# A change to a kernel

A Trainium2 kernel in raw Bass. Each change is traced through the code before it is run; then its result is given, and at the end why.

## The inputs

From the reference program:

~~~python
kernel_name = 'mk_gnn_resnorm_d4_gnn_r32_d0b686'
~~~

The reference program's inputs, by name, type and shape:

~~~text
x: float32 [3125, 256]
src: int32 [50000]
dst: int32 [50000]
edge_attr_3: float32 [50000, 3]
edge_weight: float32 [50000]
L0_gnn_weight: float32 [512, 256]
L0_gnn_bias: float32 [256]
L1_gnn_W: float32 [256, 256]
L1_gnn_a_src: float32 [8, 32]
L1_gnn_a_dst: float32 [8, 32]
L1_gnn_edge_W: float32 [256, 3]
L1_gnn_edge_b: float32 [256]
L1_gnn_bias: float32 [256]
L2_gnn_W_gcn: float32 [256, 64]
L2_gnn_b_gcn: float32 [64]
L2_gnn_g0: float32 [64]
L2_gnn_beta0: float32 [64]
L2_gnn_W1: float32 [64, 256]
L2_gnn_a_src1: float32 [4, 64]
L2_gnn_a_dst1: float32 [4, 64]
L2_gnn_b1: float32 [256]
L2_gnn_g1: float32 [256]
L2_gnn_beta1: float32 [256]
L2_gnn_W2: float32 [256, 256]
L2_gnn_a_src2: float32 [4, 64]
L2_gnn_a_dst2: float32 [4, 64]
L2_gnn_b2: float32 [256]
L2_gnn_g2: float32 [256]
L2_gnn_beta2: float32 [256]
L3_gnn_l0_w1: float32 [256, 256]
L3_gnn_l0_b1: float32 [256]
L3_gnn_l0_g1: float32 [256]
L3_gnn_l0_be1: float32 [256]
L3_gnn_l0_w2: float32 [256, 256]
L3_gnn_l0_b2: float32 [256]
L3_gnn_l0_g2: float32 [256]
L3_gnn_l0_be2: float32 [256]
L3_gnn_l1_w1: float32 [256, 256]
L3_gnn_l1_b1: float32 [256]
L3_gnn_l1_g1: float32 [256]
L3_gnn_l1_be1: float32 [256]
L3_gnn_l1_w2: float32 [256, 256]
L3_gnn_l1_b2: float32 [256]
L3_gnn_l1_g2: float32 [256]
L3_gnn_l1_be2: float32 [256]
L3_gnn_l2_w1: float32 [256, 256]
L3_gnn_l2_b1: float32 [256]
L3_gnn_l2_g1: float32 [256]
L3_gnn_l2_be1: float32 [256]
L3_gnn_l2_w2: float32 [256, 256]
L3_gnn_l2_b2: float32 [256]
~~~

## The kernel

This version passes the check below. Parts that the changes do not touch are left out, as marked.

~~~python
from contextlib import ExitStack
import concourse.bass as bass
from concourse import mybir
P = 128
N = 3125
NT = 25
NP = NT * P
E = 50000
ET = 392
EB, EQ = 4, 98
S = ET + NT - 1
SB, SQ = 4, 104
UN, HU = 16, 8
AU = 32
RING = 4
CW = 512
NC = 7
SEQ = [NC - 1] + list(range(NC - 1))
CARRY = NC * CW - ET + 1
PAD_ROW = CARRY - 1
CB = NP // P - 1
CT = 4
HOLD, GRP = 8, 5
AROW = NT * CW
ACELLS = NC * P * AROW
EDGES_T = (E + P - 1) // P
D = 256
GW = 272
DC = D // P
BIG = 1.0e30
LN_EPS = 1e-5
BN_EPS = 1e-5
L0U, L0H = 16, 4
L0N = L0U // L0H
L0IT = S // L0U
L0K = S // L0H
QU = 4
AK = 2 * 32 + 3 * 4
TRASH = NP
NACC = 4
NODE_CHUNKS = [(c * 512, min(512, NP - c * 512)) for c in range((NP + 511) // 512)]
BN_CHUNKS = [(c * 512, min(512, N - c * 512)) for c in range((N + 511) // 512)]
F32 = mybir.dt.float32
I32 = mybir.dt.int32
BF16 = mybir.dt.bfloat16
ALU = mybir.AluOpType
ACT = mybir.ActivationFunctionType
AX = mybir.AxisListType
ROWS = ["L0_gnn_bias", "L1_gnn_a_src", "L1_gnn_a_dst", "L1_gnn_bias", "L2_gnn_a_src1", "L2_gnn_a_dst1", "L2_gnn_b1",
        "L2_gnn_a_src2", "L2_gnn_a_dst2", "L2_gnn_b2", "L3_gnn_l2_b2", "L2_gnn_b_gcn"]
COLS = ["L2_gnn_g1", "L2_gnn_beta1", "L2_gnn_g2", "L2_gnn_beta2"] + [
    f"L3_gnn_l{l}_{v}" for l in range(3) for v in ("b1", "g1", "be1", "b2", "g2", "be2") if l < 2 or v in ("b1", "g1", "be1")
] + ["L2_gnn_g0", "L2_gnn_beta0"]
def build(nc, a):
    with ExitStack() as ctx:
        def sb(name, shape, dt=F32):
            return ctx.enter_context(nc.sbuf_tensor(name, shape, dt))
        def sem(name):
            return ctx.enter_context(nc.semaphore(name))
        def dram(name, shape, dt=F32):
            return nc.dram_tensor(name, shape, dt).ap()
        shared_sb = sb("shared_sb", [P, UN * GW + 2 * NP])
        slots = shared_sb[:, 0:AU * GW].rearrange("p (u w) -> p u w", u=AU)
        cols = shared_sb[:, UN * GW:UN * GW + 2 * NP].rearrange("p (c n) -> p c n", c=2)
        resid = sb("resid", [P, NT, D])
# ... lines 66 to 93 left out
        before = sb("before", [P, P])
        ones = sb("ones", [P, P])
        idx_a = sb("idx_a", [P, AU], I32)
        idx_b = sb("idx_b", [P, L0U], I32)
        small = sb("small", [P, NT, 8])
# ... lines 99 to 155 left out
        eq = l0[:, 0:2 * L0H * P].rearrange("p (u e) -> p u e", u=2 * L0H)
        msg = l0[:, 1024:1024 + L0U * D].rearrange("p (u e) -> p u e", u=L0U)
        cnt = l0[:, 5632:5632 + L0H]
        l0d = l0[:, 5640:5640 + L0H]
# ... lines 160 to 163 left out
        def edge_rows(j):
            return flat_k[0:EQ, j * EB * P:(j + 1) * EB * P].rearrange("p (b e) -> p b e", b=EB)
        adj_d, adj_s, adj_c, adj_p, adj_n = [edge_rows(j).bitcast(I32) for j in range(5)]
        adj_row, adj_m, adj_t = edge_rows(5), edge_rows(6), edge_rows(7)
# ... lines 168 to 180 left out
        flat_al = score_sb[:, NT * GW:NT * GW + S * 8]
        flat_pk = score_sb[:, NT * GW + S * 8:NT * GW + 2 * S * 8]
        h_gcn = flat_al[:, 0:NT * 3 * 32].bitcast(BF16).rearrange("p (t m d) -> p t m d", t=NT, m=3)
        rest_gcn = flat_pk[:, 0:NT * 64].rearrange("p (t d) -> p t d", t=NT)
        c_gcn = flat_pk[:, 1600:1600 + CT * 64].rearrange("p (k d) -> p k d", k=CT)
        cb_gcn = flat_pk[:, 1856:1856 + CT * 3 * 32].bitcast(BF16).rearrange("p (k m d) -> p k m d", k=CT, m=3)
        folded = flat_pk[:, 2496:2496 + 2 * D].rearrange("p (c d) -> p c d", c=2)
        crest_gcn = flat_pk[:, 2240:2240 + CT * 64].rearrange("p (k d) -> p k d", k=CT)
        h_gin = shared_sb[:, 0:NT * 3 * D // 2].bitcast(BF16).rearrange("p (t m d) -> p t m d", t=NT, m=3)
        c_gin = shared_sb[:, NT * 3 * D // 2:NT * 3 * D // 2 + 2 * CW].rearrange("p (c w) -> p c w", c=2)
        cb_gin = score_sb[:, 10240:10240 + CT * 3 * D // 2].bitcast(BF16).rearrange("p (k m d) -> p k m d", k=CT, m=3)
        rest_gin = score_sb[:, 11776:11776 + 4 * D].rearrange("p (r d) -> p r d", r=4)
        ps = ctx.enter_context(nc.psum_tensor("ps", [P, 8, 512], F32))
        table = [dram(f"table{k}", (NP, D)) for k in range(3)]
        t_adj = dram("t_adj", (ACELLS, 1), BF16)
        t_key = dram("t_key", (S, P))
        t_hi = dram("t_hi", (S, P), BF16)
        t_drel = dram("t_drel", (S, P), BF16)
        t_src = dram("t_src", (S, P))
        t_neigh = [dram(f"t_neigh{k}", (NP + P, D)) for k in range(NACC)]
        t_attr = dram("t_attr", (S, 12 * P), BF16)
        gath = [sem(f"gath{h}") for h in range(AU // HU)]
        wide_in = [sem(f"wide_in{q}") for q in range(UN // QU)]
        src_in = [sem(f"src_in{h}") for h in range(2)]
        wide0_in = [sem(f"wide0_in{h}") for h in range(2)]
        idx_ready = sem("idx_ready")
        msg_ready = sem("msg_ready")
        oh_ready = sem("oh_ready")
        step_mm = sem("step_mm")
        step_acc = sem("step_acc")
        w_ready = sem("w_ready")
        dv = sem("dv")
        scat = [sem(f"scat{k}") for k in range(NACC)]
        attr_in = [sem(f"attr_in{h}") for h in range(2)]
        key_in = [sem(f"key_in{h}") for h in range(2)]
        adj_in = [sem(f"adj_in{r}") for r in range(HOLD)]
        adj_used = sem("adj_used")
        adj_scat = sem("adj_scat")
        def runs(end, *names):
            return [(n + end, c) for n, c in names]
        def by_layer(name, *counts):
            return [(f"{name}{k}", c) for k, c in enumerate(counts)]
        turns = [(n, NT) for n in ("l0n", "x1", "x2", "gcnt", "gatt1", "gatt2", "l2r", "x3", "gint0", "gint1")]
        dense = ("gcn", "gin0", "gin1", "gin2")
        parts = [(f"{c}{n}", 1 if c else (5 if n == "gcn" else NT)) for n in dense for c in ("", "c")]
        products = [(n, NT) for n in ("l0", "l1", "gcn", "gat1", "gat2", "gin_last")]
        gin = [(n, 2 * len(NODE_CHUNKS)) for n in ("gin_mm1_0", "gin_mm2_0", "gin_mm1_1", "gin_mm2_1", "gin_mm1_2")]
        norms = [(n, 1) for n in ("gcn", "gat1", "gat2", "gin0a", "gin0b", "gin1a", "gin1b", "gin2a")]
        rooted = [(n, 1) for n in ("ln0", "deg", "ln1", "bn_gcn", "bn_gat1", "bn_gat2", "ln2", "bn_gin0a", "bn_gin0b",
                                   "bn_gin1a", "bn_gin1b", "bn_gin2a", "ln3")]
        shared = [runs("_tp", *turns), runs("_ev", *turns), runs("_mm", *products), runs("_ev", *products),
                  gin, runs("_ev", *gin), [("var_" + n, c) for n, c in rooted], [("std_" + n, c) for n, c in rooted],
                  [("bnsc_" + n, c) for n, c in norms],
                  by_layer("al_t", 8, 4, 4), by_layer("scan_f", 8, 4, 4), by_layer("scan_r", 8, 4, 4), by_layer("peak_t", 8, 4, 4),
                  by_layer("peak_ev", 8, 4, 4), by_layer("ends", 2, 2, 2), by_layer("carried", 2, 2, 2), by_layer("carry_t", 2, 2, 2),
                  by_layer("segs_done", 1, 1, 1), by_layer("lrelu", 1, 1, 1), by_layer("alpha_sub", 1, 1, 1), by_layer("exp", 1, 1, 1),
                  by_layer("scores", 1, 1, 1), by_layer("ln", 1, 1, 1, 1), by_layer("gin_z", 1, 1, 1), by_layer("gin_h", 1, 1),
                  [(f"elu_neg{k}", 2) for k in (1, 2)], [(f"elu_exp{k}", 2) for k in (1, 2)],
                  [(f"{n}{k}", 1) for k in (1, 2) for n in ("gat_in", "self_sub", "gat_out")] + [("elu2", 1)],
                  [("self_w1", 1), ("self_w2", 1)],
                  [("p0_" + n, c) for n, c in parts], [("rest_" + n, c) for n, c in parts],
                  [("p1_" + n, c) for n, c in parts], [("split_" + n, c) for n, c in parts],
                  [("carry_ev_" + n, 1) for n in dense], [("carry_tp_" + n, 1) for n in dense[1:]],
                  [("ends_" + n, NC) for n in dense], [("agg_mm_" + n, NC) for n in dense], [("agg_ev_" + n, NC) for n in dense]]
        stage = {}
        for group in shared:
            base, signal = 0, sem("s_" + group[0][0])
            for name, n in group:
                stage[name] = (signal, base)
                base += n
        def done(name):
            if name not in stage:
                stage[name] = (sem("s_" + name), 0)
            return stage[name][0]
        def count(name, n):
            return done(name), stage[name][1] + n
        block = ctx.enter_context(nc.Block())
        IDX = {n: i for i, n in enumerate(ROWS)}
        COL = {n: i for i, n in enumerate(COLS)}
        def gath_base(g):
            return 16 * HU * (S // AU) * g
        def row(name, w=D):
            return rows[:, IDX[name], 0:w]
        def vec(name, c, p=P):
            return vecs[0:p, COL[name], c:c + 1]
        roots = {f"ln{k}": (small[:, :, 0], small[:, :, 1]) for k in range(4)}
        roots["deg"] = (deg[:, :, 0], deg[:, :, 1])
        for n in ["gat1", "gat2"] + [f"gin{l}{w}" for l in range(3) for w in "ab"]:
            roots[f"bn_{n}"] = (bnsc[:, :, 2], bnsc[:, :, 3])
        roots["bn_gcn"] = (bnsc[0:64, 0:1, 2], bnsc[0:64, 0:1, 3])
        @block.sync
        def _(sp):
            def put(dst, src, s, **how):
                sp.dma_start(dst, src, **how).then_inc(s, 16)
            put(te_last_i[:, :, :], a["dst2"].rearrange("(b q) e -> q b e", b=EB)[:, :, P - 1:P], done("ld_last"), allow_slow_non_contiguous=True)
            put(adj_d, a["dst2"].rearrange("(b q) e -> q b e", b=EB), done("ld_adj"))
            put(adj_s, a["src2"].rearrange("(b q) e -> q b e", b=EB), done("ld_adj"))
            sp.wait_ge(*count("carry_set", 1))
            last_dst = a["dst2"].rearrange("(b q) e -> q b e", b=EB)[:, :, P - 1:P]
            put(prev_i[1:EQ, :].unsqueeze(2), last_dst[0:EQ - 1], done("ld_adj"), allow_slow_non_contiguous=True)
            put(prev_i[0:1, 1:EB].unsqueeze(2), last_dst[EQ - 1:EQ, 0:EB - 1], done("ld_adj"), allow_slow_non_contiguous=True)
            first = NP - CARRY
# ... lines 283 to 293 left out
            sp.wait_ge(*count("zeroed", 1))
            for k in range(NACC):
                for c in range((NP + P) // P):
                    put(t_neigh[k][c * P:(c + 1) * P, :], flat_a[:, 6400:6400 + D], done("zero_tab"))
# ... lines 298 to 307 left out
            def on_each(t, first, n):
                return t[bass.ds(first, n), :].rearrange("s e -> (s e)").unsqueeze(0).to_broadcast([P, n * P])
            sp.wait_ge(*count("key_out", 32))
            with sp.Fori(0, L0IT) as i:
                for q in range(L0N):
                    k, h = L0N * i + q, q % 2
                    sp.wait_ge(*count("key_used", k + 1))
                    sp.sem_inc(done("sp_go"), 1)
                    sp.dma_start(wide_key[:, h, :], on_each(t_key, i * L0U + q * L0H, L0H)).then_inc(key_in[h], 16)
                    sp.wait_ge(*count("l0_hot", k + 1))
                    sp.wait_ge(*count("l0_eq", k + 1))
                    sp.sem_inc(done("sp_go"), 1)
                    sp.dma_start(wide0[:, h, :], on_each(t_drel, i * L0U + q * L0H, L0H)).then_inc(wide0_in[h], 16)
                    sp.dma_start(wide_src[:, h, :], on_each(t_src, i * L0U + q * L0H, L0H)).then_inc(src_in[h], 16)
            for k in range(NACC):
                sp.wait_ge(*count("l0_scat_all", 1))
                if k >= 2:
                    sp.wait_ge(*count("l0_summed", k - 1))
                into = [flat_a[:, 0:NT * D], flat_h[:, 0:NT * D]][min(k, 1)] if k < 2 else flat_h[:, 0:NT * D]
                put(into.rearrange("p (t d) -> p t d", t=NT), t_neigh[k][0:NP, :].rearrange("(t p) d -> p t d", p=P), done(f"ld_neigh{k}"))
            for name, n in (("l0_pre", L0K + 2), ("l0_msg", L0K + 2), ("l0_sidx", L0K)):
                sp.wait_ge(*count(name, n))
            put(resid[:, :, :], a["x_pad"].rearrange("(t p) d -> p t d", p=P), done("ld_xrow"))
            sp.wait_ge(*count("l0_mm", NT))
            put(weights[:, 0:2, 0:D], a["L1_gnn_W"].rearrange("(c p) n -> p c n", p=P), done("ld_w1"))
            def put_table(k):
                sp.wait_ge(*count(["l1_ev", "gat1_ev", "gat2_ev"][k], NT))
                put(table[k].rearrange("(t p) d -> p t d", p=P), hrows[:, :, 0:D], done(f"table{k}"))
            def score_rows(k):
                sp.wait_ge(*(count("l0n_ev", NT), count("gcnt_ev", NT), count("gat_in2", 1))[k])
                with sp.Fori(0, S // UN) as i:
                    for q in range(UN // QU):
                        n = 4 * (S // UN) * k + 4 * i + q
                        sp.wait_ge(*count("hot_s", n + 1))
                        sp.sem_inc(done("sp_go"), 1)
                        if k > 0:
                            sp.wait_ge(*count("hot_t", n - S // QU + 1))
                            sp.sem_inc(done("sp_go"), 1)
                        for j, t in enumerate((t_hi, t_drel)):
                            sp.dma_start(wide[:, q, j, :], on_each(t, i * UN + q * QU, QU)).then_inc(wide_in[q], 16)
                        if k == 0:
                            sp.wait_ge(*count("scores0", 1))
                            sp.wait_ge(*count("enc_free", 4 * i + q + 1))
                            for b in range(3):
                                sp.dma_start(attr_c[32 * b:32 * b + 12, q % 2, :, :],
                                             t_attr.rearrange("s (r e) -> r s e", r=12)[:, bass.ds(i * UN + q * QU, QU), :]
                                             ).then_inc(attr_in[q % 2], 16)
            adj_view = t_adj.rearrange("(n p g w) o -> n g p (w o)", n=NC, p=P, g=NT // GRP)
            def ring_in(into, lap, first, last):
                for j in range(first, last):
                    at = lap * NC * GRP + j
                    if at >= HOLD:
                        sp.wait_ge(adj_used, at - HOLD + 1)
                    put(ring[into][:, at % HOLD, :, :].rearrange("p c w -> p (c w)"), adj_view[SEQ[j // GRP], j % GRP], adj_in[at % HOLD])
            put_table(0)
            score_rows(0)
            sp.wait_ge(*count("l1_mm", NT))
            put(weights[:, 2:4, 0:64], a["L2_gnn_W_gcn"].rearrange("(c p) n -> p c n", p=P), done("ld_gcn"))
            sp.wait_ge(*count("gcn_ev", NT))
            put(weights[0:64, 0, 0:D], a["L2_gnn_W1"], done("ld_gat1"))
            sp.wait_ge(adj_scat, 16 * EDGES_T)
            ring_in("gcn", 0, 0, NC * GRP)
            put_table(1)
            score_rows(1)
            sp.wait_ge(*count("gcn_mm", NT))
            put(weights[:, 2:4, 0:D], a["L2_gnn_W2"].rearrange("(c p) n -> p c n", p=P), done("ld_gat2"))
            put_table(2)
            score_rows(2)
            for l in range(3):
                if l == 0:
                    sp.wait_ge(*count("gat_out2", 1))
                ring_in("gin", 1 + l, 0, HOLD)
                if l == 0:
                    sp.wait_ge(*count("gat2_mm", NT))
                else:
                    sp.wait_ge(*count(f"gin_mm2_{l - 1}", 2 * len(NODE_CHUNKS)))
                put(weights[:, 0:2, 0:D], a[f"L3_gnn_l{l}_w1"].rearrange("(c p) n -> p c n", p=P), done(f"ld_gin{l}"))
                put(weights[:, 2:4, 0:D], a[f"L3_gnn_l{l}_w2"].rearrange("(c p) n -> p c n", p=P), done(f"ld_gin{l}"))
                ring_in("gin", 1 + l, HOLD, NC * GRP)
            sp.wait_ge(*count("ln3", 1))
            whole = N // P
            put(a["out"][0:whole * P, :].rearrange("(t p) d -> p t d", p=P), resid[:, 0:whole, :], done("out"))
# ... lines 390 to 392 left out
        def _(pool):
            pool.memset(carry_i[:, :], -100000)
            pool.memset(prev_i, -1).then_inc(done("carry_set"), 1)
            pool.memset(flat_a[:, 6400:6400 + D], 0.0).then_inc(done("zeroed"), 1)
            pool.iota(iota[:, :], [[1, CW]], 0, 0, allow_small_or_imprecise_dtypes=True).then_inc(done("iota"), 1)
            pool.iota(iota_p[:, :], [[0, 1]], 0, 1, allow_small_or_imprecise_dtypes=True).then_inc(done("iota"), 1)
            pool.memset(ones[:, :], 1.0).then_inc(done("iota"), 1)
            pool.wait_ge(*count("te", 1))
            for b in range(SB):
                at = bass.IndirectOffsetOnAxis(ap=te_i[:, b:b + 1], axis=0)
                pool.indirect_dma_start(key_i[:, b, :], None, a["dst2"], at).then_inc(done("key_rows"), 16)
                pool.indirect_dma_start(srow_i[:, b, :], None, a["src2"], at).then_inc(done("src_rows"), 16)
                pool.indirect_dma_start(ew_g[:, b, :], None, a["ew2"], at).then_inc(done("ew_rows"), 16)
                pool.indirect_dma_start(attr_g[:, b, :], None, a["attr"], at).then_inc(done("attr_rows"), 16)
            pool.sem_inc(done("hot_s"), UN // QU)
            pool.sem_inc(done("hot_t"), UN // QU)
            def l0_scatter(k, q, first=False):
                pool.wait_ge(*count("l0_evac", k + 3))
                pool.wait_ge(*count("l0_sidx", k + 1))
                for u in range(L0H):
                    if not first:
                        pool.wait_ge(scat[u], 16 * k)
                    pool.sem_inc(done("l0_prev" if u == L0H - 1 else "pool_go"), 1)
                    pool.indirect_dma_start(t_neigh[u], bass.IndirectOffsetOnAxis(ap=idx_b[:, q * L0H + u:q * L0H + u + 1], axis=0),
                                            msg[:, q * L0H + u, :], None, compute_op=ALU.add).then_inc(scat[u], 16)
            pool.sem_inc(done("l0_prev"), 3)
            pool.wait_ge(*count("zero_tab", 16 * NACC * (NT + 1)))
            l0_scatter(0, 0, first=True)
            with pool.Fori(0, L0IT - 1) as i:
                for q in range(1, L0N + 1):
                    l0_scatter(L0N * i + q, q % L0N)
            for q in range(1, L0N):
                l0_scatter(L0N * (L0IT - 1) + q, q)
            for u in range(L0H):
                pool.wait_ge(scat[u], 16 * L0K)
            pool.sem_inc(done("l0_scat_all"), 1)
            def one_hots(k):
                with pool.Fori(0, S // UN) as i:
                    for q in range(UN // QU):
                        n = 4 * (S // UN) * k + 4 * i + q
                        pool.wait_ge(wide_in[q], 32 * ((S // UN) * k + i + 1))
                        pool.wait_ge(*count("dst_mm", n + 1))
                        pool.sem_inc(done("pool_go"), 1)
                        pool.tensor_scalar(hot_b[:, q % 2, 1, :], wide[:, q, 1, :], iota_p[:, :], None, ALU.is_equal).then_inc(done("hot_t"), 1)
            def adjacency():
                pool.wait_ge(*count("adj_zero", 16 * NT))
                pool.wait_ge(*count("counts", 1))
                pool.wait_ge(*count("dst_mm", 3))
                pool.sem_inc(done("pool_go"), 1)
                for j in range(EDGES_T):
                    pool.indirect_dma_start(t_adj, bass.IndirectOffsetOnAxis(ap=adj_x[:, j:j + 1], axis=0), counts[:, j:j + 1],
                                            None).then_inc(adj_scat, 16)
            def carry_ends(name, ready):
                pool.wait_ge(*ready)
                for i, n in enumerate(SEQ):
                    if i >= 2:
                        pool.wait_ge(*count("agg_mm_" + name, i - 1))
                    pool.sem_inc(done("pool_go"), 1)
                    for k in range(CT):
                        last = pool.tensor_scalar(ends_at[:, i % 2, k, :], iota[:, :], carry_d[:, n, k:k + 1], None, ALU.is_equal)
                    last.then_inc(done("ends_" + name), 1)
            def gathers(g, tab, w, ready, n):
                pool.wait_ge(*count(ready, n))
                pool.wait_ge(*count("sc_dv", (UN // QU + 1) * (S // UN) * (g + 1)))
                with pool.Fori(0, S // AU) as i:
                    for h in range(AU // HU):
                        pool.wait_ge(idx_ready, (S // HU) * g + 4 * i + h + 1)
                        pool.sem_inc(done("pool_go"), 1)
                        for u in range(h * HU, h * HU + HU):
                            pool.indirect_dma_start(slots[:, u, 0:w], None, tab,
                                                    bass.IndirectOffsetOnAxis(ap=idx_a[:, u:u + 1], axis=0)).then_inc(gath[h], 16)
            adjacency()
            gathers(0, table[0], D, "table0", 16)
            carry_ends("gcn", (step_mm, AU + S))
            for k in (1, 2):
                one_hots(k)
                gathers(k, table[k], D, f"table{k}", 16)
            for l in range(3):
                carry_ends(f"gin{l}", (step_mm, AU + 3 * S) if l == 0 else count(f"agg_mm_gin{l - 1}", NC))
        @block.tensor
        def _(pe):
            pe.sem_inc(step_mm, AU)
            pe.sem_inc(done("l0_pre"), 2)
            pe.sem_inc(done("enc_free"), 2)
            pe.sem_inc(done("src_mm"), 2)
            pe.sem_inc(done("dst_mm"), 2)
            pe.sem_inc(done("l0_x"), 2)
            tn_regs = [pe.alloc_register(f"pe_tn{u}") for u in range(UN)]
            def tiles_of(first, n):
                pe.load(tn_regs[0:n], tn_i[0:1, bass.ds(first, n)])
                return [pe.snap(r, min_val=0, max_val=NT - 1) for r in tn_regs[0:n]]
            def turn(name, t_count, f_in, p_out, src, free_after, bank=0):
                for t in range(t_count):
                    if t >= 4:
                        pe.wait_ge(*count(name + "_ev", t - 3))
                    for c in range(max(1, f_in // P)):
                        w = min(f_in, P)
                        last = pe.transpose(ps[0:w, bank + t % 4, c * P:c * P + P], src(t, c), ident[:, :])
                    last.then_inc(done(name + "_tp"), 1)
# ... lines 492 to 514 left out
            def l0_x(k, h):
                at = tiles_of(k * L0H, L0H)
                pe.wait_ge(*count("l0_hot", k + 3))
                pe.wait_ge(*count("l0_msg", k + 1))
                for u in range(L0H):
                    mm = pe.matmul(ps[:, 2 * h + u // 2, (u % 2) * D:(u % 2) * D + D], hot_t0[:, h, u * P:(u + 1) * P],
                                   hrows[:, bass.ds(at[u], 1), 0:D], start=True, stop=True)
                mm.then_inc(done("l0_x"), 1)
            def l0_sums(k, h):
                pe.wait_ge(*count("l0_eq", k + 3))
                pe.wait_ge(*count("l0_msg", k + 3))
                pe.wait_ge(*count("l0_evac", k + 1))
                for u in range(L0H):
                    mm = pe.matmul(ps[:, 4 + 2 * h + u // 2, (u % 2) * D:(u % 2) * D + D], eq[:, h * L0H + u, :],
                                   slots[:, h * L0H + u, 0:D], start=True, stop=True)
                mm.then_inc(done("l0_pre"), 1)
            def l0_quarter(k, q):
                if q < L0N:
                    l0_x(k + 1, (q + 1) % 2)
                l0_sums(k, q % 2)
# ... lines 535 to 539 left out
            for q in range(L0N):
                l0_quarter(L0K - L0N + q, q if q < L0N - 1 else L0N + 1)
            pe.wait_ge(*count("l0_evac", L0K + 2))
            pe.wait_ge(*count("l0_summed", NACC - 1))
            turn("l0n", NT, D, P, lambda t, c: flat_a[:, t * D + c * P:t * D + c * P + P], 0)
            pe.wait_ge(*count("l0n_ev", NT))
            pe.wait_ge(*count("ld_x", 16))
# ... lines 547 to 556 left out
            def turn_resid(name, ready):
                pe.wait_ge(*count(ready, 1))
                turn(name, NT, D, P, lambda t, c: resid[:, t, c * P:c * P + P], 0)
                pe.wait_ge(*count(name + "_ev", NT))
            def node_rows(name, chunks, p, w, wait, n):
                pe.wait_ge(*count(wait, n))
                for t in range(NT):
                    if t >= 4:
                        pe.wait_ge(*count(name + "_ev", t - 3))
                    for j, c in enumerate(chunks):
                        mm = pe.matmul(ps[:, 4 + t % 4, 0:w], cols[0:p, j, t * P:(t + 1) * P], weights[0:p, c, 0:w],
                                       start=(j == 0), stop=(j == len(chunks) - 1))
                    mm.then_inc(done(name + "_mm"), 1)
                pe.wait_ge(*count(name + "_ev", NT))
            def look_up(k, H):
                pe.wait_ge(*count(f"scores{k}", 1))
                ahead = 2 if k == 0 else 1
                with pe.Fori(0, S // UN) as i:
                    at = tiles_of(i * UN, UN)
                    for q in range(UN // QU):
                        n = 4 * (S // UN) * k + 4 * i + q
# ... lines 578 to 597 left out
                        for j in range(QU):
                            hot = (hot_t if k == 0 else hot_b)[:, q % 2, 1, j * P:(j + 1) * P]
                            if k == 0:
                                mm = pe.matmul(ps[:, 4 + j, 0:GW], hot, hrows[:, bass.ds(at[q * QU + j], 1), :], start=True, stop=True)
                            else:
                                mm = pe.matmul(ps[:, 2 + q % 2, 24 * j:24 * j + 24], hot, dst_b[:, bass.ds(at[q * QU + j], 1), :, :],
                                               start=True, stop=True)
                        mm.then_inc(done("dst_mm"), 1)
                pe.wait_ge(*count("dst_used", 4 * (S // UN) * (k + 1) + 2))
            def max_segments(k, H):
                pe.wait_ge(*count(f"lrelu{k}", 1))
                for h in range(H):
# ... lines 610 to 613 left out
                    mm.then_inc(done(f"al_t{k}"), 1)
                for way, at in (("f", P - 1), ("r", 0)):
                    pe.wait_ge(*count(f"scan_{way}{k}", H))
                    for b in range(SB):
                        mm = pe.transpose(ps[0:H, 4, b * SQ:(b + 1) * SQ], segs[:, 0:H, b, at], ident[0:SQ, 0:SQ])
                    mm.then_inc(done(f"ends{k}"), 1)
                    pe.wait_ge(*count(f"carried{k}", 1 if way == "f" else 2))
# ... lines 621 to 631 left out
            def add_up(g, w):
                with pe.Fori(0, S // AU) as i:
                    for u in range(AU):
                        h = u // HU
                        if u % HU == 0:
                            pe.wait_ge(oh_ready, (S // HU) * g + 4 * i + h + 1)
                            pe.wait_ge(msg_ready, (S // HU) * g + 4 * i + h + 1)
                        pe.wait_ge(step_acc, S * g + AU * i + u + 1)
                        pe.matmul(ps[:, u % RING, 0:w], onehot[:, u % UN, :], slots[:, u, 0:w], start=True, stop=True).then_inc(step_mm, 1)
                pe.wait_ge(step_acc, S * (g + 1) + RING)
            def gcn_sum():
                def main(i):
                    if i >= 2:
                        pe.wait_ge(*count("agg_ev_gcn", i - 1))
                    for g in range(GRP):
                        at = GRP * i + g
                        pe.wait_ge(adj_in[at % HOLD], 16 * (at // HOLD + 1))
                        if i == 0:
                            pe.wait_ge(*count("split_gcn", g + 1))
# ... lines 651 to 656 left out
                def fold(i):
                    pe.wait_ge(*count("ends_gcn", i + 1))
                    pe.wait_ge(*count("split_cgcn", 1))
                    for v in range(1 if i == 0 else 4):
                        for k in range(CT):
                            mm = pe.matmul(ps[:, 4 * (i % 2) + v, 0:192], ends_at[:, i % 2, k, v * P:(v + 1) * P], cb_gcn[:, k, :, :],
                                           start=(i == 0 and k == 0), stop=(k == CT - 1))
                    mm.then_inc(done("agg_mm_gcn"), 1)
# ... lines 665 to 672 left out
            def gin_sum(l, turned):
                name = f"gin{l}"
                def main(i, before=None):
                    if i >= 3:
                        pe.wait_ge(*count("agg_ev_" + name, i - 2))
                    for g in range(GRP):
                        if before is not None:
                            before(g)
                        at = (1 + l) * NC * GRP + GRP * i + g
                        pe.wait_ge(adj_in[at % HOLD], 16 * (at // HOLD + 1))
                        for c in range(GRP):
                            t = GRP * g + c
# ... lines 685 to 691 left out
                def fold(i):
                    w = P if i == 0 else CW
                    pe.wait_ge(*count("ends_" + name, i + 1))
                    pe.wait_ge(*count("split_c" + name, 1))
                    for k in range(CT):
                        for m in range(3):
                            for f in range(DC):
                                mm = pe.matmul(ps[:, (6 if i == 0 else 2 * (i % 3)) + f, 0:w], cb_gin[:, k, m, f * P:(f + 1) * P],
                                               ends_at[:, i % 2, k, 0:w], start=(i == 0 and k == 0 and m == 0), stop=(k == CT - 1 and m == 2))
                    mm.then_inc(done("agg_mm_" + name), 1)
# ... lines 702 to 745 left out
                def turned(g):
                    for t in range(GRP * g + GRP if g > 0 else 0, min(GRP * g + 2 * GRP, NT)):
                        if t >= 4:
                            pe.wait_ge(*count(f"rest_gin{l}", t - 3))
                        for c in range(DC):
                            mm = pe.transpose(ps[:, 4 + t % 4, c * P:c * P + P], accum_t[:, c, t * P:(t + 1) * P], ident[:, :])
                        mm.then_inc(done(f"gint{l - 1}_tp"), 1)
                gin_sum(l, turned if l > 0 else None)
                pe.wait_ge(*count(f"ld_gin{l}", 32))
                def gin_mm(name, w0, src):
                    n = 0
                    for n0, w in NODE_CHUNKS:
                        for m in range(DC):
                            if n >= 4:
                                pe.wait_ge(*count(name + "_ev", n - 3))
                            for c in range(DC):
                                mm = pe.matmul(ps[:, 4 + n % 4, 0:w], weights[:, w0 + c, m * P:(m + 1) * P], src[:, c, n0:n0 + w],
                                               start=(c == 0), stop=(c == DC - 1))
                            mm.then_inc(done(name), 1)
                            n += 1
                    pe.wait_ge(*count(name + "_ev", n))
# ... lines 767 to 774 left out
        def _(act):
# ... lines 776 to 797 left out
            with act.Fori(0, NT) as i:
                act.dma_start(by_source[:, :, bass.ds(i, 1), :].rearrange("p n c w -> p n (c w)"), nothing).then_inc(done("adj_zero"), 16)
                for q in range(L0N):
                    l0_evac(i, q)
            for q in range(L0N):
                l0_evac(L0IT - 1, q)
            def turned(name, n_tiles, p, c, dst, bank=0):
                for t in range(n_tiles):
                    act.wait_ge(*count(name + "_tp", t + 1))
                    act.activation(dst[0:p, 0:c, t * P:(t + 1) * P], ps[0:p, bank + t % 4, 0:c * P].rearrange("p (c n) -> p c n", c=c),
                                   ACT.Copy).then_inc(done(name + "_ev"), 1)
            def root(name):
                act.wait_ge(*count("var_" + name, 1))
                src, dst = roots[name]
                act.activation(dst, src, ACT.Sqrt).then_inc(done("std_" + name), 1)
            def rows_out(name, w, scale=None):
                for t in range(NT):
                    act.wait_ge(*count(name + "_mm", t + 1))
                    act.activation(hrows[:, t, 0:w], ps[:, 4 + t % 4, 0:w], ACT.Copy,
                                   scale=1.0 if scale is None else scale(t)).then_inc(done(name + "_ev"), 1)
# ... lines 818 to 831 left out
            def src_one_hots(k):
                with act.Fori(0, S // UN) as i:
                    for q in range(UN // QU):
                        n = 4 * (S // UN) * k + 4 * i + q
                        act.wait_ge(wide_in[q], 32 * ((S // UN) * k + i + 1))
                        act.wait_ge(*count("src_mm", n + 1))
                        act.activation(apart[:, q % 2, :], wide[:, q, 0, :], ACT.Abs, bias=iota_m[:, :]).then_inc(done("apart"), 1)
                        act.wait_ge(*count("apart", 4 * (S // UN) * k + 4 * i + q + 1))
                        act.activation(hot_b[:, q % 2, 0, :], apart[:, q % 2, :], ACT.Relu, bias=ones[:, 0:1], scale=-1.0).then_inc(done("hot_s"), 1)
            def index(g, i, h):
                act.wait_ge(step_mm, S * g + AU * i + HU * h + HU)
                act.activation(idx_a[:, h * HU:h * HU + HU], src_x[:, bass.ds(i * AU + h * HU, HU)], ACT.Copy).then_inc(idx_ready, 1)
            def first_indices(g):
                for h in range(AU // HU):
                    index(g, 0, h)
            def indices(g):
                with act.Fori(1, S // AU) as i:
                    for h in range(AU // HU):
                        index(g, i, h)
            def split(name, n, src, p0, rest, p1, ready):
                for t in range(n + 1):
                    if t < n:
                        act.wait_ge(*ready(t))
                        act.activation(p0(t), src(t), ACT.Copy).then_inc(done("p0_" + name), 1)
                    if t > 0:
                        act.wait_ge(*count("rest_" + name, t))
                        act.activation(p1(t - 1), rest(t - 1), ACT.Copy).then_inc(done("p1_" + name), 1)
            def weights_of(k, H):
                for h in range(H):
                    act.wait_ge(*count(f"peak_t{k}", h + 1))
                    act.activation(peak[:, :, h], ps[:, h % 4, 0:S], ACT.Copy).then_inc(done(f"peak_ev{k}"), 1)
                act.wait_ge(*count(f"alpha_sub{k}", 1))
                act.activation(alpha[:, :, 0:H], alpha[:, :, 0:H], ACT.Exp).then_inc(done(f"exp{k}"), 1)
# ... lines 865 to 901 left out
            def biased(name, dst, bias):
                n = 0
                for n0, w in NODE_CHUNKS:
                    for m in range(DC):
                        act.wait_ge(*count(name, n + 1))
                        act.activation(dst[:, m, n0:n0 + w], ps[:, 4 + n % 4, 0:w], ACT.Identity,
                                       bias=vec(bias, m)).then_inc(done(name + "_ev"), 1)
                        n += 1
            def relu_scaled(name, buf, ready):
                act.wait_ge(*count("bnsc_" + name, 1))
                for c in range(DC):
                    last = act.activation(buf[:, c, :], buf[:, c, :], ACT.Relu, bias=bnsc[:, c, 1:2], scale=bnsc[:, c, 0:1])
                last.then_inc(done(ready), 1)
# ... lines 915 to 934 left out
        def _(dve):
            chain = [0]
            def link(ins):
                chain[0] += 1
                ins.then_inc(dv, 1)
                dve.wait_ge(dv, chain[0])
# ... lines 941 to 1013 left out
            def barrier_of(out):
                link(dve.tensor_scalar(out, out, 1.0, BIG, ALU.subtract, ALU.mult))
# ... lines 1016 to 1043 left out
            def l0_hot(k, h):
                dve.wait_ge(wide0_in[h], 8 * (k - h) + 16)
                dve.wait_ge(*count("l0_x", k + 1))
                dve.tensor_scalar(hot_t0[:, h, :], wide0[:, h, :], iota_p[:, :], None, ALU.is_equal).then_inc(done("l0_hot"), 1)
            def l0_quarter(k, q, last=False):
# ... lines 1049 to 1058 left out
                for u in range(0, L0H, 2):
                    two = slice(h * L0H + u, h * L0H + u + 2)
                    msgs = dve.tensor_tensor(slots[:, two, 0:D], ps[:, 2 * h + u // 2, :].rearrange("p (j d) -> p j d", j=2),
                                             ew_x[:, bass.ds(k * L0H + u, 2)].unsqueeze(2).to_broadcast([P, 2, D]), ALU.mult)
                msgs.then_inc(done("l0_msg"), 1)
                dve.wait_ge(*count("l0_eq", k + 3))
# ... lines 1065 to 1080 left out
            for q in range(L0N):
                l0_quarter(L0K - L0N + q, q, last=(q == L0N - 1))
            dve.wait_ge(*count("counted", L0K + 2))
            dve.tensor_copy(counts[:, :], counted_f).then_inc(done("counts"), 1)
            sums = flat_a[:, 0:NT * D]
            for k in range(1, NACC):
                dve.wait_ge(*count(f"ld_neigh{k}", 16))
                if k == 1:
# ... lines 1089 to 1093 left out
            dve.wait_ge(*count("ld_rows", 16))
            all_rows = lambda v, w=D: v.unsqueeze(1).to_broadcast([P, NT, w])
            link(dve.tensor_tensor(resid[:, :, :], resid[:, :, :], all_rows(row("L0_gnn_bias")), ALU.add))
            for t in range(NT):
# ... lines 1098 to 1143 left out
            def edge_scores(k, H):
# ... lines 1145 to 1147 left out
                with dve.Fori(0, S // UN) as i:
                    dve.tensor_tensor(lo_hot, iota[:, 0:NT].unsqueeze(1).to_broadcast([P, UN, NT]),
                                      src_lo[:, bass.ds(i * UN, UN)].unsqueeze(2).to_broadcast([P, UN, NT]), ALU.is_equal).then_inc(done("sc_dv"), 1)
                    dve.wait_ge(*count("sc_dv", first + per * i + 1))
                    for q in range(quarters):
                        n = 4 * (S // UN) * k + 4 * i + q
                        now = bass.ds(i * UN + q * QU, QU)
                        hot = lo_hot[:, q * QU:(q + 1) * QU, :].unsqueeze(2).to_broadcast([P, QU, H, NT])
                        mix1, mix2 = mixed1[:, q % 2], mixed2[:, q % 2]
# ... lines 1157 to 1223 left out
                dve.tensor_tensor(al, al, peak[:, :, 0:H], ALU.subtract).then_inc(done(f"alpha_sub{k}"), 1)
                dve.wait_ge(*count(f"exp{k}", 1))
                if H == 4:
                    link(dve.tensor_tensor(peak[:, :, 4:8], al, peak[:, :, 0:4], ALU.mult))
                dve.wait_ge(*count("adj_zero", 16 * NT))
                link(dve.memset(accum[:, :, :], 0.0))
            def add_up(g, w, H):
                columns = ps[:, 7, 0:P]
                link(dve.tensor_copy(columns, iota[:, 0:P]))
                def prepare(i, h):
                    half, pair = slice(h * HU, h * HU + HU), slice(h % 2 * HU, h % 2 * HU + HU)
                    now = bass.ds(i * AU + h * HU, HU)
                    dve.wait_ge(step_mm, S * g + AU * i + HU * h + HU + AU - UN)
                    now_w = ps[:, 5 + h % 2, 0:HU * 8].rearrange("p (u c) -> p u c", u=HU)
                    last = dve.tensor_copy(now_w[:, :, 0:H], alpha[:, now, 0:H])
                    if H == 4:
                        last = dve.tensor_copy(now_w[:, :, 4:8], peak[:, now, 4:8])
                    last.then_inc(w_ready, 1)
                    dve.tensor_tensor(onehot[:, pair, :], columns.unsqueeze(1).to_broadcast([P, HU, P]),
                                      drel[:, now].unsqueeze(2).to_broadcast([P, HU, P]), ALU.is_equal).then_inc(oh_ready, 1)
                    dve.wait_ge(w_ready, (S // HU) * g + 4 * i + h + 1)
                    dve.wait_ge(gath[h], gath_base(g) + 16 * HU * i + 16 * HU)
                    v = slots[:, half, 0:D].rearrange("p u (h d) -> p u h d", h=H)
                    dve.tensor_tensor(v, v, now_w[:, :, 0:H].unsqueeze(3).to_broadcast([P, HU, H, D // H]), ALU.mult)
                    dve.tensor_copy(slots[:, half, D:D + 8], now_w).then_inc(msg_ready, 1)
                def add(i, h):
                    dve.load(tn_regs, tn_i[0:1, bass.ds(i * AU + h * HU, HU)])
                    for u in range(HU):
                        at = dve.snap(tn_regs[u], min_val=0, max_val=NT - 1)
                        dve.wait_ge(step_mm, S * g + AU * i + HU * h + u + AU + 1)
                        dve.wait_ge(step_acc, S * g + AU * i + HU * h + u + RING)
                        bank = ps[:, u % RING, 0:w]
                        to = accum[:, bass.ds(at, 1), 0:w]
                        dve.tensor_tensor(to, to, bank.unsqueeze(1), ALU.add).then_inc(step_acc, 1)
                halves = AU // HU
                prepare(0, 0)
                with dve.Fori(0, S // AU - 1) as i:
                    for h in range(halves):
                        prepare(i + (h + 1) // halves, (h + 1) % halves)
                        add(i, h)
                i = S // AU - 1
                for h in range(halves):
                    if h < halves - 1:
# ... lines 1267 to 1269 left out
            def split(name, n, src, p0, rest, p1, p2):
                for t in range(n + 1):
                    if t < n:
                        dve.wait_ge(*count("p0_" + name, t + 1))
                        dve.tensor_tensor(rest(t), src(t), p0(t), ALU.subtract).then_inc(done("rest_" + name), 1)
                    if t > 0:
                        dve.wait_ge(*count("p1_" + name, t))
                        dve.tensor_tensor(p2(t - 1), rest(t - 1), p1(t - 1), ALU.subtract).then_inc(done("split_" + name), 1)
            heads = lambda v, H, w: v.unsqueeze(3).to_broadcast([P, NT, H, w])
            def batch_norm(name, buf, p, n_c, g, be):
                for c in range(n_c):
# ... lines 1281 to 1298 left out
            softmax(0, 8)
            link(dve.memset(slots[:, :, D + 8:D + 9], 1.0))
            add_up(0, D + 9, 8)
            link(dve.tensor_scalar(small[:, :, :], accum[:, :, D:D + 8], 1e-10, None, ALU.max))
# ... lines 1303 to 1307 left out
            link(dve.tensor_scalar(deg[:, :, 0], accum[:, :, D + 8], 1.0, 1.0, ALU.add, ALU.max))
            dve.sem_inc(done("var_deg"), 1)
            layer_norm(1)
            dve.wait_ge(*count("std_deg", 1))
            dve.reciprocal(deg[:, :, 1], deg[:, :, 1]).then_inc(done("dinv"), 1)
            five = lambda g: slice(GRP * g, GRP * g + GRP)
            split("gcn", 5, lambda g: hrows[:, five(g), 0:64], lambda g: h_gcn[:, five(g), 0, :], lambda g: rest_gcn[:, five(g), :],
                  lambda g: h_gcn[:, five(g), 1, :], lambda g: h_gcn[:, five(g), 2, :])
            dve.wait_ge(adj_used, GRP)
            dve.tensor_reduce(c_gcn, ps[:, 0:4, 0:192].rearrange("p v (m d) -> p v d m", m=3), AX.X, ALU.add).then_inc(done("carry_ev_gcn"), 1)
            split("cgcn", 1, lambda g: c_gcn, lambda g: cb_gcn[:, :, 0, :], lambda g: crest_gcn, lambda g: cb_gcn[:, :, 1, :],
                  lambda g: cb_gcn[:, :, 2, :])
            fold(1, 4, 64, (0,), "L2_gnn_a_src1", "L2_gnn_a_dst1", "ld_gat1")
            for i, n in enumerate(SEQ):
# ... lines 1322 to 1337 left out
            for k in (1, 2):
# ... lines 1339 to 1349 left out
                link(dve.tensor_scalar(small[:, :, 0:4], m, 0.0, -1.0, ALU.max, ALU.mult))
                dve.sem_inc(done(f"self_sub{k}"), 1)
                if k == 1:
                    fold(2, 4, P, (2, 3), "L2_gnn_a_src2", "L2_gnn_a_dst2", "ld_gat2")
# ... lines 1354 to 1367 left out
                for c in range(DC):
                    link(dve.tensor_scalar(cols[:, c, :], cols[:, c, :], 0.0, None, ALU.max))
                    dve.wait_ge(*count(f"elu_exp{k}", c + 1))
                    link(dve.scalar_tensor_tensor(cols[:, c, :], accum_t[:, c, :], -1.0, cols[:, c, :], ALU.add, ALU.add))
                dve.sem_inc(done("gat_in2" if k == 1 else "elu2"), 1)
            for t in range(NT):
                dve.wait_ge(*count("l2r_tp", t + 1))
# ... lines 1375 to 1377 left out
            for l in range(3):
                split(f"gin{l}", NT, (lambda t: resid[:, t, :]) if l == 0 else (lambda t: ps[:, 4 + t % 4, 0:D]),
                      lambda t: h_gin[:, t, 0, :], lambda t: rest_gin[:, t % 4, :], lambda t: h_gin[:, t, 1, :], lambda t: h_gin[:, t, 2, :])
                split(f"cgin{l}", 1, lambda t: ps[:, 6:8, :].rearrange("p b (k d) -> p (b k) d", k=2), lambda t: cb_gin[:, :, 0, :],
                      lambda t: rest_gin[:, :, :], lambda t: cb_gin[:, :, 1, :], lambda t: cb_gin[:, :, 2, :])
                if l == 0:
                    dve.wait_ge(*count("x3_ev", NT))
                for i, n in enumerate(SEQ):
                    w = P if i == 0 else CW
                    to = accum_t[:, :, n * CW:n * CW + w]
                    if i == 0:
                        link(dve.tensor_tensor(to, to, ps[:, 0:2, 0:w], ALU.add))
                    at = 6 if i == 0 else 2 * (i % 3)
                    dve.wait_ge(*count(f"agg_mm_gin{l}", i + 1))
                    dve.tensor_tensor(to, to, ps[:, at:at + 2, 0:w], ALU.add).then_inc(done(f"agg_ev_gin{l}"), 1)
                dve.wait_ge(*count(f"gin_mm1_{l}_ev", 2 * len(NODE_CHUNKS)))
                batch_norm(f"gin{l}a", cols, P, 2, f"L3_gnn_l{l}_g1", f"L3_gnn_l{l}_be1")
# ... lines 1395 to 1403 left out
def kernel(**inputs):
# ... lines 1405 to 1409 left out
    def tiles(x, fill, n):
        out = np.full((n * P,) + x.shape[1:], fill, x.dtype)
        out[:E] = x
        return out.reshape((n, P) + x.shape[1:])
    src, dst = v["src"].astype(np.int32), v["dst"].astype(np.int32)
    arrays["src2"] = tiles(src, NP - 1, ET)
# ... lines 1416 to 1421 left out
    for b in range(3):
        arrays["attr_w"][32 * b:32 * b + 12] = np.tile(np.concatenate([v["L1_gnn_edge_W"].T, v["L1_gnn_edge_b"][None]], 0), (3, 1))
# ... lines 1424 to 1440 left out
    aps = {k: nc.dram_tensor("in_" + k, x.shape, mybir.dt.from_np(x.dtype), kind="ExternalInput").ap() for k, x in arrays.items()}
    aps["out"] = nc.dram_tensor("out_0", (N, D), F32, kind="ExternalOutput").ap()
# ... lines 1443 to 1446 left out
~~~

## The check

Each version is built for the chip and then run in the instruction-level simulator with its race detector on. The run must end, and the outputs must be finite and agree with the reference within bounds. A version can fail by a data race, a semaphore race, a deadlock, NaN or inf, wrong values, a read of memory that it has not written, or a refusal by the build. The simulator fills memory that was never written with NaN and refuses most reads of bytes that still belong to an earlier tile.

## Change 1, to the kernel above

~~~diff
--- before.py
+++ after.py
@@ -21,6 +21,7 @@
 CB = NP // P - 1
 CT = 4
 HOLD, GRP = 8, 5
+FLIGHT = 4
 AROW = NT * CW
 ACELLS = NC * P * AROW
 EDGES_T = (E + P - 1) // P
@@ -440,6 +441,8 @@
                 pool.wait_ge(*count("dst_mm", 3))
                 pool.sem_inc(done("pool_go"), 1)
                 for j in range(EDGES_T):
+                    if j >= FLIGHT:
+                        pool.wait_ge(adj_scat, 16 * (j - FLIGHT + 1))
                     pool.indirect_dma_start(t_adj, bass.IndirectOffsetOnAxis(ap=adj_x[:, j:j + 1], axis=0), counts[:, j:j + 1],
                                             None).then_inc(adj_scat, 16)
             def carry_ends(name, ready):
@@ -458,7 +461,14 @@
                     for h in range(AU // HU):
                         pool.wait_ge(idx_ready, (S // HU) * g + 4 * i + h + 1)
                         pool.sem_inc(done("pool_go"), 1)
+                        landed = lambda at, n: pool.wait_ge(gath[at], gath_base(g) + 16 * HU * i + 16 * n)
                         for u in range(h * HU, h * HU + HU):
+                            if u % HU == 0 and h > 0:
+                                landed(h - 1, HU + 1 - FLIGHT)
+                                pool.sem_inc(done("pool_go"), 1)
+                            elif u % HU in (FLIGHT, FLIGHT + 2):
+                                landed(h, u % HU + 1 - FLIGHT)
+                                pool.sem_inc(done("pool_go"), 1)
                             pool.indirect_dma_start(slots[:, u, 0:w], None, tab,
                                                     bass.IndirectOffsetOnAxis(ap=idx_a[:, u:u + 1], axis=0)).then_inc(gath[h], 16)
             adjacency()
~~~

### Trace

1. Hunks.
   - Hunk 1 adds the constant `FLIGHT = 4`. It allocates nothing.
   - Hunk 2, in `adjacency()`, adds a Pool wait on `adj_scat` before indirect scatter j for j >= 4. The scatter reads `adj_x[:, j]` and `counts[:, j]` and writes `t_adj`.
   - Hunk 3, in `gathers()`, adds `landed`, which waits on `gath[h-1]` or `gath[h]` at u%HU = 0 (h > 0), 4 and 6. Each wait is followed by a `pool_go` increment. The gathers still write `slots[:, u, 0:w]`.

2. Sizes. EDGES_T = (50000+127)//128 = 391. S = 392+25-1 = 416, so S//AU = 13, with AU//HU = 4 halves per trip. `gath_base(g)` = 16·8·13·g = 1664g. This agrees with 13 trips of eight DMAs at +16 on each `gath[h]`.

3. Can the adjacency wait starve?
   - At j = 4 the Pool waits for `adj_scat` >= 16, and scatters 0 to 3 have been issued (64 to come).
   - At j = 200 it waits for 16·197 = 3152, with 200 issued (3200).
   - At j = 390 it waits for 16·387 = 6192, with 6240 issued.
   
   Every target lies below what has been issued, and the DMAs wait on nothing further. There is no hang.

4. What can meet the adjacency wait? All scatters end with `.then_inc(adj_scat, 16)`.
   - At j = 4, scatters 0, 1, 2 and 3 are all outstanding, and nothing waited between them. The target of 16 is one DMA's worth out of four that add to the same counter.
   - The Trainium skill's DMA page says the 16 engines finish independently and each posts its own +1. It says that with two DMAs in flight on one semaphore, `sem >= 16·(k+1)` can pass before DMA k has landed, because the later DMA's early completions fill the count. It asks for one semaphore per in-flight slot.
   - So the value 16 can be made of increments from scatters 0 to 3 in any mixture. Being on one Pool queue does not close this, since that page gives no order between two DMAs there.
   - At j = 200 the target is 3152 with 3200 issued, so three or four scatters can again fill it. The ambiguity recurs on all 387 trips that wait.

5. Did the earlier code contain such a partial wait on `adj_scat`? SP's `sp.wait_ge(adj_scat, 16 * EDGES_T)` needs 6256, the sum of all 391 scatters, so no subset can meet it. The new waits are of a different kind. `scat[u]` likewise waits for 16·k with one scatter outstanding per u, and `adj_in` has a semaphore for each of HOLD slots.

6. Gather waits at g = 0, i = 0, h = 0.
   - Gathers 0 to 3 are issued, then `landed(0, 1)` waits for `gath[0]` >= 16, with four DMAs outstanding on that semaphore.
   - Gathers 4 and 5 go, then `landed(0, 3)` waits for 48 with six issued (96).
   - Gathers 6 and 7 go. At h = 1, u = 8, `landed(0, 5)` waits for 80 with 128 issued.
   
   The targets are reachable, but each can be met by different subsets. For i = 6 the offset is 768, giving 784, 816 and 848. At i = 12 they are 1552, 1584 and 1616 out of 1664. The same ambiguity holds throughout.

7. Do the gather waits disturb data? The consumer still has `dve.wait_ge(gath[h], gath_base(g) + 16 * HU * i + 16 * HU)`, the full total of eight. Slots are rewritten only after `idx_ready`, which follows `index`'s `step_mm` wait. No data access relies on the partial counts, so a data race or wrong values do not follow from them.

8. Other legality. `landed` is used within the trip that defines it, with the current `i` and `g`, so the late binding is harmless. Inside the Fori, each new wait is followed by `sem_inc(done("pool_go"), 1)`, as neighbouring code does. Outside it, the adjacency waits have constant targets, as `ring_in` has. `pool_go` extra increments meet no printed wait. No operand or memory size changes.

9. Weighing. The waits are satisfiable and data stays ordered by the full-count waits, so a hang or wrong result is unlikely. The first fault is in `adjacency()` at j = 4: `adj_scat` >= 16 with four scatters of 16 outstanding on one semaphore, a wait that different increments can meet. The gather waits repeat it. The remaining doubt is whether the detector treats completions of one Pool queue as ordered. The forecast is a semaphore race.

Verdict before the run: it fails with a semaphore race (chance of passing: 27 in 100).

### Result

The version failed with a semaphore race.

~~~text
SemaphoreRace: Pool (I-1109) waits for semaphore $136 adj_scat >= 16, which can be met by Pool (I-1097) (incremented it to 16) and also by Pool (I-1106) (incremented it to 64): on hardware the wait may pass after either.
~~~

## Trying a fix

Steps 4 and 6 found this: `adj_scat >= 16` is the Pool wait at `j = 4`; I-1097, raising it to 16, is scatter 0, and I-1106, raising it to 64, is scatter 3. Each wait must count everything issued on its semaphore, so scatters and gathers go in batches of `FLIGHT`.

~~~diff
--- before.py
+++ after.py
@@ -442,6 +442,6 @@
                 pool.sem_inc(done("pool_go"), 1)
                 for j in range(EDGES_T):
-                    if j >= FLIGHT:
-                        pool.wait_ge(adj_scat, 16 * (j - FLIGHT + 1))
+                    if j > 0 and j % FLIGHT == 0:
+                        pool.wait_ge(adj_scat, 16 * j)
                     pool.indirect_dma_start(t_adj, bass.IndirectOffsetOnAxis(ap=adj_x[:, j:j + 1], axis=0), counts[:, j:j + 1],
                                             None).then_inc(adj_scat, 16)
@@ -465,8 +465,8 @@
                         for u in range(h * HU, h * HU + HU):
                             if u % HU == 0 and h > 0:
-                                landed(h - 1, HU + 1 - FLIGHT)
+                                landed(h - 1, HU)
                                 pool.sem_inc(done("pool_go"), 1)
-                            elif u % HU in (FLIGHT, FLIGHT + 2):
-                                landed(h, u % HU + 1 - FLIGHT)
+                            elif u % HU == FLIGHT:
+                                landed(h, FLIGHT)
                                 pool.sem_inc(done("pool_go"), 1)
                             pool.indirect_dma_start(slots[:, u, 0:w], None, tab,
~~~

Before scatter 4 the target is 64, all that four scatters give; before scatter 388 it is 6208. A gather wait asks for 64 or 128 beyond the trip's base, again everything issued on that `gath[h]`. Later increments follow the wait on Pool. No semaphore is added, and every target is reachable. What remains is a fault in left-out lines or in how a register-valued wait is judged inside the Fori, which weighs little. Chance of passing: 91 in 100.

The patched version passed the check.

The run confirms that whole-batch waits in both loops pass; it was not run on a chip, and neither hunk was tested alone. This cures the fault, but gives up the rolling window: all four DMAs land before the next goes. The limit is not held where a new trip starts: at `h = 0` no wait covers `gath[3]`, so that half's last four gathers may still be outstanding. A full-count wait there would mend it. The try's sentence that each wait must count everything issued on its semaphore is too strict as a general rule: an uncounted increment is safe when it is ordered after the wait, or after the increments that the wait counted. A semaphore for each slot in flight could keep the rolling window, because each wait would then count every DMA issued on its own semaphore; SP would have to await the full count of each.

## Why change 1 failed

The message names two increments that can each meet the wait, and the Trainium skill's DMA page gives the reason: the 16 engines finish independently, so early increments of a later DMA can fill a count meant for an earlier one. Before the change `adj_scat` had one printed wait, SP's for the full 6256, and DVE awaited each `gath[h]` in full groups of eight.

On a chip the wait could indeed pass before scatter 0 lands. The printed code shows no output harmed: the wait is only a throttle, the passing kernel has none there, and SP still awaits all 6256. Chip run: not run.

The trace in hindsight. The forecast was right, and step 4 decided it. Its remark that the page gives no order between two DMAs there holds for their completion: descriptors on one engine's queue start in order, and an increment lands after that engine's earlier writes, but a later data write may finish before an earlier one, and nothing orders DMAs across the 16 engines.

The result settles the doubt in step 9: for this wait on `adj_scat` the detector does not take completions of one Pool queue as ordered. The ambiguity of the gather waits in step 6 is the same in kind, but no run showed it, since the check stopped at `adj_scat`; the patched version has replaced those waits by full counts of four and eight gathers. Step 7 holds.

To carry over. When a wait asks for less than what has been issued on its semaphore, check every increment that it does not count. Such an increment is safe if it is ordered after the wait, or after the increments that the wait counted. If it is ordered after neither, then with several DMAs in flight on one semaphore the count does not tell which one landed.
